# A change to a kernel

A Trainium2 kernel in raw Bass. Each change is traced through the code before it is run; then its result is given, and at the end why.

## The inputs

From the reference program:

~~~python
kernel_name = 'mk_prb_d2_jaxref_r4_4f7185'
~~~

The reference program's inputs, by name, type and shape:

~~~text
L0_attn_x: float32 [16, 512, 256]
L0_attn_Wq: float32 [1024, 256]
L0_attn_Wk: float32 [1024, 256]
L0_attn_Wv: float32 [1024, 256]
L0_attn_Wa: float32 [1024, 256]
L0_attn_ba: float32 [1024]
L0_attn_Wb: float32 [16, 256]
L0_attn_bb: float32 [16]
L0_attn_Wg: float32 [1024, 256]
L0_attn_Wo: float32 [256, 1024]
L0_attn_qcw: float32 [1024, 1, 4]
L0_attn_qcb: float32 [1024]
L0_attn_kcw: float32 [1024, 1, 4]
L0_attn_kcb: float32 [1024]
L0_attn_vcw: float32 [1024, 1, 4]
L0_attn_vcb: float32 [1024]
L0_attn_ln_w: float32 [64]
L0_attn_ln_b: float32 [64]
L0_ffn_W_base: float32 [256, 256]
L0_ffn_b_base: float32 [256]
L0_ffn_gate_W: float32 [10, 256]
L0_ffn_gate_b: float32 [10]
L0_ffn_lora_down: float32 [10, 4, 256]
L0_ffn_lora_up: float32 [10, 256, 4]
L1_attn_w_qkv: float32 [256, 768]
L1_attn_b_qkv: float32 [768]
L1_attn_w_out: float32 [256, 256]
L1_attn_b_out: float32 [256]
L1_ffn_kernel: float32 [256, 256]
L1_ffn_bias: float32 [256]
L1_ffn_a: float32 [256, 16]
L1_ffn_b: float32 [16, 256]
~~~

## The kernel

This version passes the check below. Parts that the changes do not touch are left out, as marked.

~~~python
import numpy as np
import concourse.bass as bass
from concourse import mybir
from contextlib import ExitStack
B, T, HID = 16, 512, 256
H, DK, DV, TAPS = 16, 64, 64, 4
HD = H * DV
C = 16
GB = 8
GROUPS = B // GB
P = GB * C
STEPS = (T // C) * GROUPS
HP = H // 2
MT = 3 * HD // 128
ROW = DV + C
SLOT = DV + 2 * C
E, R = 10, 4
ER = E * R
EPS = 1e-5
F1_USES, F2_USES = 10, 4
F_USES = F1_USES + F2_USES
F_BANKS = 2
# ... lines 23 to 29 stand in the diff
POOL_OPS = DECAY_OPS + 2 + 3 * SHARED_FROM + 2 * (C - SHARED_FROM)
RSQRT_OPS = 14
H1, D1 = 16, 16
NT = T // 128
PARTS = 3
PAIRS = [(q, k) for q in range(PARTS) for k in range(PARTS - q)]
ROWS = D1 * len(PAIRS)
QK_TILES = 2 * H1 // 8
RSQRT_MAGIC = float(0x5F3759DF)
ROUND = 1.5 * 2.0 ** 23
f32 = mybir.dt.float32
bf16 = mybir.dt.bfloat16
i32 = mybir.dt.int32
u32 = mybir.dt.uint32
ALU = mybir.AluOpType
ACT = mybir.ActivationFunctionType
AX = mybir.AxisListType
def due(value):
    return not isinstance(value, int) or value > 0
def held(engine, passed):
    engine.sem_inc(passed, 1)
def rsqrt_ops(nc, y, v, t, link):
    link(nc.vector.tensor_scalar(t.bitcast(i32), v.bitcast(i32), 1, None, ALU.logical_shift_right))
    link(nc.vector.tensor_scalar(y.bitcast(i32), t.bitcast(i32), -1.0, RSQRT_MAGIC, ALU.mult, ALU.add))
    for _ in range(3):
        link(nc.vector.tensor_tensor(t, y, y, ALU.mult))
        link(nc.vector.tensor_tensor(t, t, v, ALU.mult))
        link(nc.vector.tensor_scalar(t, t, -0.5, 1.5, ALU.mult, ALU.add))
        link(nc.vector.tensor_tensor(y, y, t, ALU.mult))
def dma_of(sems, n, g, ahead, each=16):
    return sems[(g + ahead) % GROUPS], each * (n + (g + ahead) // GROUPS + 1)
def slot_loop(engine, slot, first, last, loop):
    for s in range(first, loop[0]):
# ... lines 63 to 66 left out
    for s in range(loop[1] + 1, last + 1):
        slot(s, (s - s % 2) // 2, s % 2, s, s)
def layer0_recurrence(nc, ins, o_dram):
    def dram(name, shape):
        return nc.dram_tensor(name, shape, f32).ap()
    prod_dram = [dram(f"prod_dram{g}", [GB * 4, P, ROW]) for g in range(GROUPS)]
# ... lines 73 to 78 left out
    with ExitStack() as ctx:
        def sb(name, shape, dt=f32):
            return ctx.enter_context(nc.sbuf_tensor(name, shape, dt))
        def ps(name, shape):
            return ctx.enter_context(nc.psum_tensor(name, shape, f32))
        def sem(name):
            return ctx.enter_context(nc.semaphore(name))
# ... lines 86 to 97 left out
        y = sb("y", [128, MT, GB, TAPS - 1 + C])
        halo = sb("halo", [128, 2, MT, GB, TAPS - 1])
        z = sb("z", [128, MT, P])
        sg = sb("sg", [128, 2, HP, P])
        bt = sb("bt", [H, P])
        vt, at = (sg[:, i].rearrange("p h t -> p (h t)") for i in range(2))
        st = [sb(f"st{g}", [128, GB, HP, SLOT]) for g in range(GROUPS)]
        decay_or_prod = sb("decay_or_prod", [128, GB * HP * DV])
        db = decay_or_prod[:].rearrange("p (m i) -> p m i", i=DV)
        prod = decay_or_prod[:, 0:GB * 4 * ROW].rearrange("p (b c) -> p b c", b=GB)
        kp = sb("kp", [128, C, ROW])
        qp = sb("qp", [128, 2, C, ROW])
        vb = sb("vb", [128, 2, C, DV])
        ab = sb("ab", [128, 2, C, DV])
        nb = sb("nb", [128, 2, C])
        eb = sb("eb", [128, C, DV])
        acb = sb("acb", [128, DV])
        t2 = sb("t2", [128, C - 1, DV])
        pt2 = sb("pt2", [128, C, DV])
        share = sb("share", [128, len(SHARES), DV])
        kt = sb("kt", [P, 2, HD])
        xd = sb("xd", [P, H, 2, DV])
        norm_work = sb("norm_work", [P, 11])
        bst, mv, var, rs, rstmp = (norm_work[:, a:b] for a, b in ((0, 6), (6, 8), (8, 9), (9, 10), (10, 11)))
# ... lines 122 to 127 stand in the diff
        x_in = [sem(f"x_in{g}") for g in range(GROUPS)]
        xn_ready, norm_chain = sem("xn_ready"), sem("norm_chain")
        f_filled, f_freed = sem("f_filled"), sem("f_freed")
        p_filled, p_freed = sem("p_filled"), sem("p_freed")
        d_filled, d_freed = sem("d_filled"), sem("d_freed")
        keys_placed = sem("keys_placed")
        conv_chain, sg_ready, silu_done = sem("conv_chain"), sem("sg_ready"), sem("silu_done")
        halo_done, bneg_done = sem("halo_done"), sem("bneg_done")
        a_wr, beta_wr, v_wr, p_wr, qp_in, kp_in, vb_in, ab_in, nb_in, upd_wr, xd_in, dec_wr, db_in, o_wr = (
            [sem(f"{name}{g}") for g in range(GROUPS)] for name in
            ("a_wr", "beta_wr", "v_wr", "p_wr", "qp_in", "kp_in", "vb_in", "ab_in", "nb_in", "upd_wr", "xd_in",
# ... lines 139 to 144 stand in the diff
        def valid(lo, hi):
            return 0 <= lo and hi < STEPS
        def updates(lo, hi):
            return 0 <= lo and hi < STEPS - GROUPS
        @block.sync
        def _(sp):
            for tile, src in (
                (wqkv[:], ins["wqkv"].rearrange("(k p) n -> p k n", p=128)),
                (wa[:], ins["wa"].rearrange("(k p) n -> p k n", p=128)),
                (wbeta[:], ins["wbeta"].rearrange("(k p) n -> p k n", p=128)),
                (ba[:], ins["L0_attn_ba"].rearrange("(a n) -> a n", a=1)),
                (bb[:], ins["L0_attn_bb"].rearrange("(n a) -> n a", a=1)),
                (conv_w[:], ins["conv_w"]),
                (conv_b[:], ins["conv_b"]),
            ):
                sp.dma_start(tile, src).then_inc(consts_in, 16)
            def load_x(n, g):
                src = x[GB * g:GB * g + GB].rearrange("b (n t) c -> n b t c", t=C)
                sp.dma_start(xt[:], src[bass.ds(n, 1)]).then_inc(x_in[g], 16)
            def slot(s, n, g, lo, hi):
                o = 1 - g
                if valid(lo + 2, hi + 2):
                    if due(s + 2):
                        sp.wait_ge(xn_ready, s + 2)
                    held(sp, sp_passed)
                    load_x(n + 1, g)
                if updates(lo - 1, hi - 1):
# ... lines 172 to 176 left out
                    for par in range(2):
                        src = decay_dram[o].rearrange("(m two) i -> two m i", two=2)[par:par + 1]
                        sp.dma_start(db[64 * par:64 * par + 64], src.to_broadcast([64, GB * HP, DV])).then_inc(db_in[o], 16)
                    sp.wait_ge(solve_chain, SOLVE_OPS * (t + 1))
# ... lines 181 to 184 left out
                    sp.dma_start(upd_dram[o].rearrange("b h t i -> (b h) (t i)"), eb[:]).then_inc(upd_wr[o], 16)
# ... lines 186 to 193 left out
                if valid(lo, hi):
                    sp.wait_ge(*dma_of(p_wr, n, g, 0))
                    held(sp, sp_passed)
                    if due(SOLVE_OPS * s):
                        sp.wait_ge(solve_chain, SOLVE_OPS * s)
                        held(sp, sp_passed)
                    src = prod_dram[g].rearrange("m (h k r) c -> (m h) k r c", h=4, k=2)
                    sp.dma_start(kp[:], src[:, 0]).then_inc(kp_in[g], 16)
# ... lines 202 to 204 left out
                    sp.dma_start(qp[:, g], src[:, 1]).then_inc(qp_in[g], 16)
                if valid(lo + 1, hi + 1):
# ... lines 207 to 212 left out
                    sp.dma_start(vb[:, o], v_dram[o].rearrange("t b h i -> (b h) t i")).then_inc(vb_in[o], 16)
# ... lines 214 to 218 left out
                    sp.dma_start(nb[:, o], beta_dram[o].rearrange("b h t -> (b h) t")).then_inc(nb_in[o], 16)
                if updates(lo, hi):
# ... lines 221 to 226 left out
                if valid(lo - 1, hi - 1):
# ... lines 228 to 231 left out
                    sp.dma_start(dst[bass.ds(n - 1 + g, 1)].rearrange("o t b h i -> (o b h) t i"), qp[:, o, :, 0:DV]).then_inc(o_wr[o], 16)
                if lo == LAST:
# ... lines 234 to 237 left out
        def _(pool):
# ... lines 239 to 243 left out
            def slot(s, n, g, lo, hi):
                if not valid(lo, hi):
                    return
                base, made = POOL_OPS * s, [0]
                def link(ins, back=0):
                    made[0] += 1
                    ins.then_inc(pool_chain, 1)
                    pool.wait_ge(pool_chain, base + made[0] - back)
                pool.wait_ge(*dma_of(ab_in, n, g, 0))
                pool.wait_ge(*dma_of(nb_in, n, g, 0))
                if updates(lo - 1, hi - 1):
                    pool.wait_ge(*dma_of(upd_wr, n, g, -1))
                if due(SOLVE_OPS * s):
                    pool.wait_ge(solve_chain, SOLVE_OPS * s)
                held(pool, pool_passed)
                link(nc.gpsimd.tensor_copy(eb[:, C - 2, :], ab[:, g, C - 1, :]))
                for r in range(C - 3, -1, -1):
                    link(nc.gpsimd.tensor_tensor(eb[:, r, :], eb[:, r + 1, :], ab[:, g, r + 1, :], ALU.mult))
                if updates(lo - 1, hi - 1):
                    pool.wait_ge(*dma_of(dec_wr, n, g, -1))
                link(nc.gpsimd.tensor_tensor(acb[:], eb[:, 0, :], ab[:, g, 0, :], ALU.mult))
                link(nc.gpsimd.tensor_tensor(eb[:, 0:C - 1], eb[:, 0:C - 1],
                                             nb[:, g, 0:C - 1].unsqueeze(2).to_broadcast([128, C - 1, DV]), ALU.mult))
                held(pool, pool_passed)
                link(nc.gpsimd.tensor_copy(eb[:, C - 1, :], nb[:, g, C - 1:C].to_broadcast([128, DV])))
                pool.wait_ge(*dma_of(qp_in, n, g, 0))
                for r in range(C):
                    q = qp[:, g, r:C, 0:DV]
                    w = C - r
                    shared = r >= SHARED_FROM
                    link(nc.gpsimd.tensor_tensor(q, q, ab[:, g, r:r + 1, :].to_broadcast([128, w, DV]), ALU.mult), 0 if shared else 1)
                    if shared:
                        at_ = SHARES.index((r, r))
# ... lines 277 to 283 stand in the diff
                    link(nc.gpsimd.tensor_tensor(q, q, pt2[:, 0:w], ALU.add))
                assert made[0] == POOL_OPS
            slot_loop(pool, slot, FIRST, LAST, LOOP)
        @block.tensor
        def _(pe):
            pe.wait_ge(consts_in, 16 * 7)
            pe.wait_ge(ident_done, 2)
            pe.wait_ge(init_done, 1)
            def use(s, k):
                if due(F_USES * s + k - F_BANKS + 1):
                    pe.wait_ge(f_freed, F_USES * s + k - F_BANKS + 1)
                return f_bank[k % F_BANKS]
            def update(s, n, g):
                pe.wait_ge(f_freed, F_USES * s + F1_USES + 2)
                pe.wait_ge(*dma_of(xd_in, n, g, 0, 16 * GB))
                for u in range(8):
                    q, hh = u // 2, u % 2
                    if due(8 * s + u - 1):
                        pe.wait_ge(d_freed, 8 * s + u - 1)
                    for k in range(4):
                        for par in range(2):
                            h = 2 * (4 * hh + k) + par
                            mm = nc.tensor.matmul(d_bank[u % 2][64 * par:64 * par + 64, 128 * k:128 * k + 128],
                                                  kt[32 * q:32 * q + 32, g, DK * h:DK * h + DK],
# ... lines 308 to 316 left out
            def products(s, n, g):
                if due(8 * (s - 1)):
                    pe.wait_ge(d_freed, 8 * (s - 1))
                pe.wait_ge(silu_done, 3 * s + 1)
                pe.wait_ge(keys_placed, s + 1)
                for b in range(GB):
                    if due(8 * s + b - 1):
                        pe.wait_ge(p_freed, 8 * s + b - 1)
                    held(pe, pe_passed)
                    for hq in range(4):
                        for hpo in range(2):
                            for par in range(2):
                                at_ = 32 * (2 * hpo + par)
                                slot_ = st[g][64 * par:64 * par + 64, b, 2 * hq + hpo, :]
                                mm = nc.tensor.matmul(p_bank[b % 2][at_:at_ + 32, ROW * hq:ROW * hq + ROW],
                                                      slot_[:, DV:DV + 2 * C], slot_[:, 0:ROW], start=True, stop=True)
                    mm.then_inc(p_filled, 1)
            def front1(s, n, g):
                bank = use(s, 0)
                pe.wait_ge(xn_ready, s + 1)
                for k in range(2):
                    mm = nc.tensor.transpose(bank[:, 128 * k:128 * k + 128], xn[:, 128 * k:128 * k + 128], ident[:])
                mm.then_inc(f_filled, 1)
                pe.wait_ge(f_freed, F_USES * s + 1)
                for j in range(6):
                    bank = use(s, 1 + j)
                    for i in range(4):
                        m = 4 * j + i
                        for k in range(2):
                            mm = nc.tensor.matmul(bank[:, 128 * i:128 * i + 128], wqkv[:, k, 128 * m:128 * m + 128],
                                                  xnT[:, g, k, :], start=k == 0, stop=k == 1)
                    mm.then_inc(f_filled, 1)
                for j in range(2):
                    bank = use(s, 7 + j)
                    for k in range(2):
                        nc.tensor.matmul(bank[:], xnT[:, g, k, :], wa[:, k, 512 * j:512 * j + 512], start=k == 0, stop=False)
                    nc.tensor.matmul(bank[:], ones[:], ba[:, 512 * j:512 * j + 512], start=False, stop=True).then_inc(f_filled, 1)
                bank = use(s, 9)
                for k in range(2):
                    mm = nc.tensor.matmul(bank[0:H, 0:P], wbeta[:, k, :], xnT[:, g, k, :], start=k == 0, stop=k == 1)
                mm.then_inc(f_filled, 1)
            def slot(s, n, g, lo, hi):
                if updates(lo - 1, hi - 1):
                    update(s - 1, n - 1 + g, 1 - g)
                if valid(lo + 1, hi + 1):
                    front2(s + 1, n + g, 1 - g)
                    products(s + 1, n + g, 1 - g)
                if valid(lo + 2, hi + 2):
                    front1(s + 2, n + 1, g)
            slot_loop(pe, slot, FIRST, LAST, LOOP)
        @block.scalar
        def _(act):
# ... lines 369 to 371 left out
                return f_bank[k % F_BANKS]
            def sigmoids(s, n, g):
                if due(dma_of(v_wr, n, g, -1)[1]):
                    act.wait_ge(*dma_of(v_wr, n, g, -1))
                act.wait_ge(*dma_of(a_wr, n, g, 0))
                for j in range(3):
                    act.wait_ge(conv_chain, CONV_OPS * s + CONV_OPS // 3 * (j + 1))
                    if due(3 * s + j - 1):
                        act.wait_ge(silu_done, 3 * s + j - 1)
                    nc.scalar.activation(sg[:, j % 2], z[:, HP * j:HP * j + HP, :], ACT.Sigmoid,
                                         scale=float(DK) ** 0.5 if j == 1 else 1.0).then_inc(sg_ready, 1)
            def front2(s, n, g):
                act.wait_ge(silu_done, 3 * s + 2)
                if due(8 * (s - 1)):
                    act.wait_ge(p_filled, 8 * (s - 1))
                nc.scalar.activation(st[g][:, :, :, DV:DV + C], z[:, HP:2 * HP, :].rearrange("p h (b t) -> p b h t", b=GB),
                                     ACT.Copy).then_inc(keys_placed, 1)
                if due(8 * (s - 1)):
                    act.wait_ge(d_filled, 8 * (s - 1))
                for j in range(4):
                    bank = filled(s, F1_USES + j)
                    dst = kt[:, g] if j < 2 else vt
                    nc.scalar.activation(dst[:, 512 * (j % 2):512 * (j % 2) + 512], bank[:], ACT.Copy).then_inc(f_freed, 1)
                act.wait_ge(f_freed, F_USES * (s + 1))
# ... lines 396 to 404 stand in the diff
                        last = nc.scalar.activation(share[:, SHARES.index((r, t))], vb[:, g, r, :], ACT.Copy,
                                                    scale=qp[:, g, t, DV + r:DV + r + 1])
                    last.then_inc(shares_done, 1)
            def products(s, n, g):
                if due(dma_of(p_wr, n, g, -1)[1]):
                    act.wait_ge(*dma_of(p_wr, n, g, -1))
                for b in range(GB):
                    act.wait_ge(p_filled, 8 * s + b + 1)
                    nc.scalar.activation(prod[:, b, :], p_bank[b % 2][:, 0:4 * ROW], ACT.Copy).then_inc(p_freed, 1)
                act.wait_ge(p_freed, 8 * s + 8)
                if due(dma_of(qp_in, n, g, -2)[1]):
                    act.wait_ge(*dma_of(qp_in, n, g, -2))
                if due(dma_of(kp_in, n, g, -2)[1]):
                    act.wait_ge(*dma_of(kp_in, n, g, -2))
                act.dma_start(prod_dram[g].rearrange("m p c -> p m c"), prod.rearrange("p b (q c) -> p (b q) c", c=ROW)).then_inc(p_wr[g], 16)
            def front1(s, n, g):
                if due(3 * s):
                    act.wait_ge(silu_done, 3 * s)
                if due(F_USES * s):
                    act.wait_ge(f_filled, F_USES * s)
                nc.scalar.activation(y[:, :, :, 0:TAPS - 1], halo[:, g], ACT.Copy).then_inc(halo_done, 1)
                act.wait_ge(halo_done, s + 1)
                bank = filled(s, 0)
                nc.scalar.activation(xnT[:, g].rearrange("p k t -> p (k t)"), bank[:, 0:2 * P], ACT.Copy).then_inc(f_freed, 1)
                for j in range(6):
                    bank = filled(s, 1 + j)
                    now = bank[:].rearrange("p (m b t) -> p m b t", m=4, b=GB)
                    for i in range(4):
                        m = 4 * j + i
                        nc.scalar.activation(z[:, m, :], bank[:, 128 * i:128 * i + 128], ACT.Identity,
                                             bias=conv_b[:, m:m + 1], scale=conv_w[:, m, TAPS - 1:TAPS])
                    nc.scalar.activation(halo[:, g, 4 * j:4 * j + 4], now[:, :, :, C - TAPS + 1:], ACT.Copy)
                    nc.scalar.activation(y[:, 4 * j:4 * j + 4, :, TAPS - 1:], now, ACT.Copy).then_inc(f_freed, 1)
                for j in range(2):
                    bank = filled(s, 7 + j)
                    nc.scalar.activation(at[:, 512 * j:512 * j + 512], bank[:], ACT.Sigmoid).then_inc(f_freed, 1)
                act.wait_ge(f_freed, F_USES * s + 9)
                if due(dma_of(ab_in, n, g, -2)[1]):
                    act.wait_ge(*dma_of(ab_in, n, g, -2))
                act.dma_start(a_dram[g].rearrange("t b h i -> b t (h i)"), at).then_inc(a_wr[g], 16)
                bank = filled(s, 9)
                if due(dma_of(beta_wr, n, g, -1)[1]):
                    act.wait_ge(*dma_of(beta_wr, n, g, -1))
                nc.scalar.activation(bt[:], bank[0:H, 0:P], ACT.Sigmoid, bias=bb[:]).then_inc(f_freed, 1)
                act.wait_ge(f_freed, F_USES * s + 10)
                nc.scalar.activation(bt[:], bt[:], ACT.Copy, scale=-1.0).then_inc(bneg_done, 1)
                act.wait_ge(bneg_done, s + 1)
                if due(dma_of(nb_in, n, g, -2)[1]):
# ... lines 453 to 458 stand in the diff
                    products(s + 1, n + g, 1 - g)
                if valid(lo + 2, hi + 2):
                    front1(s + 2, n + 1, g)
                if valid(lo, hi):
                    shares(s, g, range(SHARED_FROM, C))
            slot_loop(act, slot, FIRST, LAST, LOOP)
        @block.vector
        def _(dve):
            for g in range(2):
                nc.vector.memset(st[g][:, :, :, 0:DV], 0.0)
            nc.vector.memset(xd[:], 0.0)
            nc.vector.memset(ones[:], 1.0)
            nc.vector.memset(halo[:], 0.0)
            dve.wait_ge(consts_in, 16 * 7)
            nc.vector.tensor_scalar(conv_w[:, HP:2 * HP, :], conv_w[:, HP:2 * HP, :], float(DK) ** -0.5, None, ALU.mult)
            nc.vector.tensor_scalar(conv_b[:, HP:2 * HP], conv_b[:, HP:2 * HP], float(DK) ** -0.5, None, ALU.mult).then_inc(init_done, 1)
            dve.wait_ge(init_done, 1)
            def conv(s, k):
                j, tap = k // (TAPS - 1), k % (TAPS - 1)
                dve.wait_ge(f_freed, F_USES * s + j + 2)
                for i in range(4):
                    m = 4 * j + i
                    if tap:
                        dve.wait_ge(conv_chain, CONV_OPS * s + 4 * k + i - 3)
                    zz = z[:, m, :].rearrange("p (b t) -> p b t", b=GB)
                    nc.vector.scalar_tensor_tensor(
                        out=zz, in0=y[:, m, :, tap:tap + C], scalar=conv_w[:, m, tap:tap + 1], in1=zz,
                        op0=ALU.mult, op1=ALU.add).then_inc(conv_chain, 1)
            def silu(s, g, j):
                if j == 0 and due(8 * (s - 1)):
# ... lines 489 to 491 left out
                if j == 0:
                    nc.vector.tensor_tensor(st[g][:, :, :, DV + C:DV + 2 * C], v.rearrange("p h (b t) -> p b h t", b=GB),
                                            sg[:, 0].rearrange("p h (b t) -> p b h t", b=GB),
                                            ALU.mult).then_inc(silu_done, 1)
                else:
                    nc.vector.tensor_tensor(v, v, sg[:, j % 2], ALU.mult).then_inc(silu_done, 1)
            def decay(s, n, g):
# ... lines 499 to 501 left out
                nc.vector.tensor_tensor(sv.rearrange("p b h i -> p (b h) i"), sv.rearrange("p b h i -> p (b h) i"), db[:],
                                        ALU.mult).then_inc(decayed, 1)
# ... lines 504 to 511 left out
            def norm(s, n, g, meanwhile):
                base, made = (3 + RSQRT_OPS) * s, [0]
                def link(ins):
                    made[0] += 1
                    ins.then_inc(norm_chain, 1)
                    meanwhile()
                    dve.wait_ge(norm_chain, base + made[0])
                dve.wait_ge(x_in[g], 16 * (n + 1))
                link(nc.vector.bn_stats(bst[:], xt[:]))
                held(dve, dve_passed)
                link(nc.vector.bn_aggr(mv[:], bst[:]))
                link(nc.vector.tensor_scalar(var[:], mv[:, 1:2], EPS, None, ALU.add))
                rsqrt_ops(nc, rs[:], var[:], rstmp[:], link)
                if due(F_USES * (s - 1) + 1):
                    dve.wait_ge(f_filled, F_USES * (s - 1) + 1)
                nc.vector.tensor_scalar(xn[:], xt[:], mv[:, 0:1], rs[:], ALU.subtract, ALU.mult).then_inc(xn_ready, 1)
            def solve(s, n, g, update):
                adds = ADDS_BEFORE
                base, made = SOLVE_OPS * s, [0]
                def link(ins, back=0):
                    made[0] += 1
                    ins.then_inc(solve_chain, 1)
                    dve.wait_ge(solve_chain, base + made[0] - back)
                dve.wait_ge(*dma_of(qp_in, n, g, 0))
                dve.wait_ge(*dma_of(kp_in, n, g, 0))
# ... lines 537 to 552 stand in the diff
                        if update:
                            state(s - 1, 1 - g, u)
                        adds += 1
                dve.wait_ge(pool_chain, POOL_OPS * s + DECAY_OPS + 2)
                dve.wait_ge(solve_chain, base + made[0])
                link(nc.vector.tensor_tensor(eb[:], vb[:, g], eb[:], ALU.mult))
                assert made[0] == SOLVE_OPS
            def slot(s, n, g, lo, hi):
                update, front = updates(lo - 1, hi - 1), valid(lo + 1, hi + 1)
                if front:
                    conv(s + 1, 0)
                    conv(s + 1, 1)
                taps = iter(range(2, TAP_GROUPS))
                def more_taps():
                    k = next(taps, None)
                    if k is not None and front:
                        conv(s + 1, k)
                if valid(lo + 2, hi + 2):
                    norm(s + 2, n + 1, g, more_taps)
                for _ in range(TAP_GROUPS):
                    more_taps()
                if front:
                    for j in range(3):
                        silu(s + 1, 1 - g, j)
                if update:
                    decay(s - 1, n - 1 + g, 1 - g)
                    for u in range(ADDS_BEFORE):
                        state(s - 1, 1 - g, u)
                if valid(lo, hi):
                    solve(s, n, g, update)
            slot_loop(dve, slot, FIRST, LAST, LOOP)
WORK_BANKS = 3
HALVES = 2 * NT
SCORES_IN = (4, 3, 3, 2, 2, 2, 0, 0)
# ... lines 587 to 589 left out
def scores_in(half):
    first = sum(SCORES_IN[:half])
    return range(first, first + SCORES_IN[half])
# ... lines 593 to 617 left out
class Turn:
    def __init__(self, b, attention, tiles):
        names = turn_uses(attention, tiles)
        self.place, count = {}, [0] * WORK_BANKS
        for n, name in enumerate(names):
# ... lines 623 to 625 left out
        first, full = ([len(turn_uses(*w)[k::WORK_BANKS]) for k in range(WORK_BANKS)] for w in ((False, True), (True, True)))
        self.before = [0] * WORK_BANKS if not attention else [first[k] + full[k] * b for k in range(WORK_BANKS)]
    def count(self, name):
        bank, n = self.place[name]
# ... lines 630 to 637 left out
def layer0_end_and_layer1(nc, ins, o_dram, out):
    x = ins["L0_attn_x"]
    part_dram = [nc.dram_tensor(f"part_dram{m}", [PARTS, D1, 8, T], bf16).ap() for m in range(QK_TILES)]
    with ExitStack() as ctx:
        def sb(name, shape, dt=f32):
            return ctx.enter_context(nc.sbuf_tensor(name, shape, dt))
        def ps(name, shape):
            return ctx.enter_context(nc.psum_tensor(name, shape, f32))
        def sem(name):
            return ctx.enter_context(nc.semaphore(name))
# ... lines 648 to 724 left out
        w_bank = [ps(f"w_bank{i}", [128, 512]) for i in range(WORK_BANKS)]
        e_bank = [ps(f"e_bank{i}", [128, 2, 512]) for i in range(2)]
        o_bank = ps("o_bank", [128, 512])
        consts_in, ident_done, init_done, init_chain, init_pe = map(
            sem, ("consts_in2", "ident_done2", "init_done2", "init_chain", "init_pe"))
        w_filled = [sem(f"w_filled{i}") for i in range(WORK_BANKS)]
        w_freed = [sem(f"w_freed{i}") for i in range(WORK_BANKS)]
        px_in, ot_in = [sem(f"px_in{i}") for i in range(2)], [sem(f"ot_in{i}") for i in range(2)]
        stat_chain, tile_ready, gate_chain, gates_tanh, normed, affine = map(
            sem, ("stat_chain", "tile_ready", "gate_chain", "gates_tanh", "normed", "affine"))
        affine_chain, og_done, pxb_done, x1b_done = map(sem, ("affine_chain", "og_done", "pxb_done", "x1b_done"))
        hw_ready, xn2_chain, xn2_ready, nmax_chain, nmax_ready = map(
            sem, ("hw_ready", "xn2_chain", "xn2_ready", "nmax_chain", "nmax_ready"))
        e_filled, e_freed, pv_done, oa_done, joined, rden_done = map(
            sem, ("e_filled", "e_freed", "pv_done", "oa_done", "joined", "rden_done"))
        part_chain, parts_ready, second_part = map(sem, ("part_chain", "parts_ready", "second_part"))
        first_part = sem("first_part")
        part_wr = [sem(f"part_wr{m}") for m in range(QK_TILES)]
        stack_in = [sem(f"stack_in{m}") for m in range(QK_TILES)]
        out_wr = [sem(f"out_wr{i}") for i in range(2)]
        out_done = sem("out_done")
        sp_passed, pe_passed, dve_passed = map(sem, ("sp_passed2", "pe_passed2", "dve_passed2"))
# ... lines 747 to 756 left out
        def _(sp):
# ... lines 758 to 761 left out
            def spread(a):
                return row(a).to_broadcast([128, HID])
            loads = (
# ... lines 765 to 767 left out
                (ln_w[:], row(ins["L0_attn_ln_w"]).to_broadcast([128, DV])),
                (ln_b[:], row(ins["L0_attn_ln_b"]).to_broadcast([128, DV])),
# ... lines 770 to 783 left out
            def read_stack(m, b):
# ... lines 785 to 788 left out
                for runs in (PARTS, PARTS - 1, 1):
                    rows = slice(row_, row_ + D1 * runs)
                    if m % 2 == 0:
                        src = part_dram[m][PARTS - runs:PARTS - runs + 1].to_broadcast([runs, D1, 8, T])
                        sp.dma_start(qs[rows, h:h + 8, :], src).then_inc(stack_in[m], 16)
                    else:
                        sp.dma_start(ks[rows, h:h + 8, :], part_dram[m][0:runs]).then_inc(stack_in[m], 16)
                    row_ += D1 * runs
            def body(b, turn, attention, tiles_, more):
# ... lines 798 to 803 left out
                if tiles_:
# ... lines 805 to 810 left out
                    for first in range(0, QK_TILES, 2):
                        for m in (first, first + 1):
                            write_parts(m, QK_TILES * (b + 1))
                        for m in (first, first + 1):
# ... lines 815 to 817 left out
        def _(pool):
# ... lines 819 to 823 left out
            def body(b, turn, attention, tiles_, more):
# ... lines 825 to 827 left out
                for j in range(NT):
# ... lines 829 to 835 left out
                    nc.gpsimd.tensor_tensor(o, o, ln_w[:].unsqueeze(1).to_broadcast([128, H, DV]), ALU.mult).then_inc(affine_chain, 1)
                    pool.wait_ge(affine_chain, t + 1)
                    nc.gpsimd.tensor_tensor(o, o, ln_b[:].unsqueeze(1).to_broadcast([128, H, DV]), ALU.add).then_inc(affine, 1)
# ... lines 839 to 1031 left out
        def _(act):
            act.wait_ge(init_done, 1)
            def body(b, turn, attention, tiles_, more):
# ... lines 1035 to 1041 left out
                def maxima(j):
                    for i in (2, 3):
                        bank, freed = place("max", j, i)
                        act.wait_ge(*filled("max", j, i))
                        nc.scalar.activation(qs[ROWS:ROWS + PARTS, 4 * j + i, :], bank[ROWS:ROWS + PARTS, :], ACT.Copy).then_inc(freed, 1)
# ... lines 1047 to 1052 left out
                def tile_rows(j):
                    bank, freed = place("xn", j)
                    act.wait_ge(*filled("xn", j))
                    nc.scalar.activation(xnT[:].rearrange("p k t -> p (k t)"), bank[:, 0:256], ACT.Copy).then_inc(freed, 1)
                def gates(j):
# ... lines 1058 to 1067 left out
                    nc.scalar.activation(lh[:], bank[:, 0:E + ER], ACT.Copy).then_inc(freed, 1)
                def norm_heads(j, quarter):
# ... lines 1070 to 1072 left out
                    for h in range(4 * quarter, 4 * quarter + 4):
                        last = nc.scalar.activation(o[:, h, :], o[:, h, :], ACT.Identity, bias=nmr[:, h:h + 1], scale=rs[:, h + 1:h + 2])
                    if quarter == 3:
                        last.then_inc(normed, 1)
# ... lines 1077 to 1080 left out
                def gated(j):
                    bank, freed = place("lora", j)
                    act.wait_ge(*filled("lora", j))
                    nc.scalar.activation(hwT[0:ER, :], bank[0:ER, 0:128], ACT.Copy).then_inc(freed, 1)
                    for h in range(2):
                        bank, freed = place("og", j, h)
                        act.wait_ge(*filled("og", j, h))
                        nc.scalar.activation(ogT[:, 4 * h:4 * h + 4].rearrange("p m t -> p (m t)"), bank[:], ACT.Copy).then_inc(freed, 1)
                if attention:
                    maxima(0)
                for j in range(NT):
# ... lines 1092 to 1105 left out
                    if attention:
                        act.wait_ge(pv_done, NT * (NT * b + j + 1))
                        nc.scalar.activation(oa[:], o_bank[:], ACT.Copy).then_inc(oa_done, 1)
                        if j + 1 < NT:
                            maxima(j + 1)
                if tiles_:
                    for k in range(2):
                        bank, freed = place("xn2", k)
                        act.wait_ge(*filled("xn2", k))
                        nc.scalar.activation(xn2T[:, k, :], bank[:], ACT.Copy).then_inc(freed, 1)
                    def second(m):
                        act.wait_ge(part_chain, QK_TILES * bt + m + 1)
                        nc.scalar.activation(parts[:, m, 1, :], left[:, m], ACT.Copy).then_inc(second_part, 1)
# ... lines 1119 to 1127 left out
                if attention:
                    for t in range(NT // 2):
                        bank, freed = place("joined", t)
                        act.wait_ge(*filled("joined", t))
                        nc.scalar.activation(aoT[:, :, 256 * t:256 * t + 256].rearrange("p k (i q) -> p i k q", i=2),
                                             bank[:].rearrange("p (i k q) -> p i k q", i=2, k=2), ACT.Copy).then_inc(freed, 1)
# ... lines 1134 to 1140 left out
        def _(dve):
# ... lines 1142 to 1152 left out
            start(nc.vector.tensor_scalar(scale[:, 0:1], w_bank[1][:, 0:1], 1.0 / 7.0, None, ALU.mult))
            start(nc.vector.reciprocal(scale[:, 1:2], scale[:, 0:1]))
            start(nc.vector.tensor_scalar(wffn[:], kern[:], scale[:, 1:2], None, ALU.mult))
            start(nc.vector.tensor_scalar(wffn[:], wffn[:], ROUND, None, ALU.add))
            start(nc.vector.tensor_scalar(wffn[:], wffn[:], ROUND, -8.0, ALU.subtract, ALU.max))
            start(nc.vector.tensor_scalar(wffn[:], wffn[:], 7.0, scale[:, 0:1], ALU.min, ALU.mult))
# ... lines 1159 to 1161 left out
            start(nc.vector.tensor_scalar(ln_w[:], ln_w[:], 0.5, None, ALU.mult))
            start(nc.vector.tensor_scalar(ln_b[:], ln_b[:], 0.5, None, ALU.mult))
            start(nc.vector.tensor_scalar(lup[:], lup[:], 1.0 / R, None, ALU.mult))
# ... lines 1165 to 1177 left out
                def link(ins_):
                    made[0] += 1
                    ins_.then_inc(sem_, 1)
                    dve.wait_ge(sem_, base + made[0])
                return link
            def body(b, turn, attention, tiles_, more):
# ... lines 1184 to 1198 left out
                def maxima(j):
# ... lines 1200 to 1203 left out
                    link(nc.vector.tensor_tensor(nleft[:], nmax[:], npart[:, :, 0], ALU.subtract))
                    link(nc.vector.tensor_copy(npart[:, :, 1], nleft[:]))
                    nc.vector.tensor_tensor(npart[:, :, 2], nleft[:], npart[:, :, 1], ALU.subtract).then_inc(nmax_ready, 1)
# ... lines 1207 to 1211 left out
                def join(j):
# ... lines 1213 to 1217 left out
                    nc.vector.tensor_tensor(ao[:, :, 4 * j:4 * j + 4, :], o[:, :, 0:D1].rearrange("p (t i) d -> p t i d", t=NT),
                                            rden[:].rearrange("p (t i) -> p t i", t=NT).unsqueeze(3).to_broadcast([128, NT, 4, D1]),
                                            ALU.mult).then_inc(freed, 1)
                    dve.wait_ge(*emptied("heads", j))
                    dve.sem_inc(joined, 1)
                def stats(bt, j):
# ... lines 1224 to 1233 left out
                    for h in range(H):
                        last = nc.vector.bn_stats(bst[:, h, :], ot[:, j % 2, h, :])
                    link(last)
                    link(nc.vector.tensor_tensor(m2[:], bst[:, 0:H, 1], bst[:, 0:H, 4], ALU.add))
                    link(nc.vector.tensor_tensor(dm[:], bst[:, 0:H, 1], bst[:, 0:H, 4], ALU.subtract))
                    link(nc.vector.tensor_tensor(dm[:], dm[:], dm[:], ALU.mult))
                    link(nc.vector.tensor_tensor(vs[:], bst[:, 0:H, 2], bst[:, 0:H, 5], ALU.add))
                    link(nc.vector.scalar_tensor_tensor(out=vs[:], in0=dm[:], scalar=DV / 4.0, in1=vs[:], op0=ALU.mult, op1=ALU.add))
                    link(nc.vector.tensor_scalar(var[:, 1:], vs[:], 1.0 / DV, EPS, ALU.mult, ALU.add))
                    rsqrt_ops(nc, rs[:], var[:], rstmp[:], link)
                    nc.vector.scalar_tensor_tensor(out=nmr[:], in0=m2[:], scalar=-0.5, in1=rs[:, 1:], op0=ALU.mult, op1=ALU.mult)
                    nc.vector.tensor_scalar(xn[:], px[:, j % 2], mv[:, 0:1], rs[:, 0:1], ALU.subtract, ALU.mult).then_inc(tile_ready, 1)
                def experts(j):
# ... lines 1247 to 1254 left out
                    link(nc.vector.tensor_tensor(dtop[:], top[:, 1:2], top[:, 0:1], ALU.subtract))
                def expert_weights(j):
# ... lines 1257 to 1259 left out
                    link(nc.vector.tensor_scalar(topw[:], topt[:], 0.5, 0.5, ALU.mult, ALU.add))
                    link(nc.vector.tensor_scalar(wexp[:, 0], iota[:], topf[:, 0:1], topw[:, 0:1], ALU.is_equal, ALU.mult))
                    link(nc.vector.tensor_scalar(wexp[:, 1], iota[:], topf[:, 1:2], topw[:, 1:2], ALU.is_equal, ALU.mult))
                    link(nc.vector.tensor_tensor(wexp[:, 0], wexp[:, 0], wexp[:, 1], ALU.add))
                    nc.vector.tensor_tensor(hw[:].rearrange("p (e r) -> p e r", r=R), lh[:, E:].rearrange("p (e r) -> p e r", r=R),
                                            wexp[:, 0].unsqueeze(2).to_broadcast([128, E, R]), ALU.mult).then_inc(hw_ready, 1)
                def gate(j):
# ... lines 1267 to 1270 left out
                    nc.vector.scalar_tensor_tensor(out=o, in0=gl[:], scalar=1.0, in1=o, op0=ALU.add, op1=ALU.mult).then_inc(og_done, 1)
# ... lines 1272 to 1283 left out
                def project(use, t):
                    bank, freed = place(use, t)
                    dve.wait_ge(*filled(use, t))
                    if use == "v":
                        nc.vector.tensor_tensor(v[:, 2 * t:2 * t + 2, :, 0:D1], bank[:].rearrange("p (t h d) -> p t h d", t=2, d=D1),
                                                bv[:].rearrange("p (h d) -> p h d", d=D1).unsqueeze(1).to_broadcast([128, 2, H1, D1]),
# ... lines 1290 to 1323 left out
                if tiles_:
# ... lines 1325 to 1327 left out
                    for t in range(NT):
                        nc.vector.tensor_scalar(xn2[:, t, :], x1[:, t, :], mv2[:, t, 0:1], rs2[:, t:t + 1], ALU.subtract, ALU.mult).then_inc(xn2_ready, 1)
# ... lines 1330 to 1333 left out
                if tiles_:
                    for m in range(QK_TILES):
# ... lines 1336 to 1340 left out
                        nc.vector.scalar_tensor_tensor(out=left[:, m], in0=bank[:], scalar=bqk[:, m:m + 1], in1=parts[:, m, 0, :],
                                                       op0=ALU.add, op1=ALU.subtract).then_inc(freed, 1)
# ... lines 1343 to 1345 left out
                        nc.vector.tensor_tensor(parts[:, m, 2, :], left[:, m], parts[:, m, 1, :], ALU.subtract).then_inc(parts_ready, 1)
# ... lines 1347 to 1392 left out
~~~

## The check

Each version is built for the chip and then run in the instruction-level simulator with its race detector on. The run must end, and the outputs must be finite and agree with the reference within bounds. A version can fail by a data race, a semaphore race, a deadlock, NaN or inf, wrong values, a read of memory that it has not written, or a refusal by the build. The simulator fills memory that was never written with NaN and refuses most reads of bytes that still belong to an earlier tile.

## Change 1, to the kernel above

~~~diff
--- before.py
+++ after.py
@@ -23,7 +23,10 @@
 CONV_OPS = MT * (TAPS - 1)
 SHARED_FROM = 11
 SHARES = [(r, t) for r in range(SHARED_FROM, C) for t in range(r, C)]
-SOLVE_OPS = 2 + C + 3 * (C - 1) + 1
+DOT_BLOCKS = ((0, 4), (4, 9), (9, 15))
+SOLVE_OPS = 1 + len(DOT_BLOCKS) + C + 3 * (C - 1) + 1
+def solved(r):
+    return 2 + 4 * r + 1 + min(max(r - 1, 0), len(DOT_BLOCKS) - 1)
 ADDS_BEFORE, ADDS_PER_ROW = 2, 2
 TAP_GROUPS = 6 * (TAPS - 1)
 DECAY_OPS = C
@@ -122,6 +125,7 @@
         p_bank = [ps(f"p_bank{i}", [128, 512]) for i in range(2)]
         f_bank = [ps(f"f_bank{i}", [128, 512]) for i in range(F_BANKS)]
         d_bank = [ps(f"d_bank{i}", [128, 512]) for i in range(2)]
+        rows_bank = ps("rows_bank", [128, C, DV])
         consts_in = sem("consts_in")
         ident_done = sem("ident_done")
         init_done = sem("init_done")
@@ -139,6 +143,7 @@
              "dec_wr", "db_in", "o_wr"))
         solve_chain, pool_chain = sem("solve_chain"), sem("pool_chain")
         decayed, shares_done = sem("decayed"), sem("shares_done")
+        rows_in = sem("rows_in")
         sp_passed, pool_passed, pe_passed, dve_passed = map(sem, ("sp_passed", "pool_passed", "pe_passed", "dve_passed"))
         FIRST, LOOP, LAST = -2, (4, STEPS - 5), STEPS
         block = ctx.enter_context(nc.Block())
@@ -277,7 +282,7 @@
                         pool.wait_ge(shares_done, (C - SHARED_FROM) * s + r - SHARED_FROM + 1)
                         link(nc.gpsimd.tensor_tensor(q, q, share[:, at_:at_ + w], ALU.add))
                         continue
-                    pool.wait_ge(solve_chain, SOLVE_OPS * s + 2 + 4 * r + 1)
+                    pool.wait_ge(solve_chain, SOLVE_OPS * s + solved(r))
                     link(nc.gpsimd.tensor_tensor(
                         pt2[:, 0:w], qp[:, g, r:C, DV + r:DV + r + 1].to_broadcast([128, w, DV]),
                         vb[:, g, r:r + 1, :].to_broadcast([128, w, DV]), ALU.mult))
@@ -396,9 +401,14 @@
                 if due(dma_of(vb_in, n, g, -2)[1]):
                     act.wait_ge(*dma_of(vb_in, n, g, -2))
                 act.dma_start(v_dram[g].rearrange("t b h i -> b t (h i)"), vt).then_inc(v_wr[g], 16)
+            def seed_rows(s, n, g):
+                act.wait_ge(*dma_of(kp_in, n, g, 0))
+                if due(SOLVE_OPS * s):
+                    act.wait_ge(solve_chain, SOLVE_OPS * s)
+                nc.scalar.activation(rows_bank[:, 1:C], kp[:, 1:C, 0:DV], ACT.Copy).then_inc(rows_in, 1)
             def shares(s, g, tokens):
                 for r in tokens:
-                    act.wait_ge(solve_chain, SOLVE_OPS * s + 2 + 4 * r + 1)
+                    act.wait_ge(solve_chain, SOLVE_OPS * s + solved(r))
                     if r == SHARED_FROM and due(POOL_OPS * s):
                         act.wait_ge(pool_chain, POOL_OPS * s)
                     for t in range(r, C):
@@ -453,6 +463,8 @@
                     act.wait_ge(*dma_of(nb_in, n, g, -2))
                 act.dma_start(beta_dram[g].rearrange("b h t -> h b t"), bt[:].rearrange("h (b t) -> h b t", b=GB)).then_inc(beta_wr[g], 16)
             def slot(s, n, g, lo, hi):
+                if valid(lo, hi):
+                    seed_rows(s, n, g)
                 if valid(lo + 1, hi + 1):
                     sigmoids(s + 1, n + g, 1 - g)
                     front2(s + 1, n + g, 1 - g)
@@ -537,16 +549,30 @@
                 dve.wait_ge(*dma_of(vb_in, n, g, 0))
                 dve.wait_ge(*dma_of(ab_in, n, g, 0))
                 dve.wait_ge(*dma_of(nb_in, n, g, 0))
-                for dots in (qp[:, g, :, DV:ROW], kp[:, :, DV:ROW]):
-                    link(nc.vector.tensor_tensor(dots, dots, nb[:, g:g + 1, :].to_broadcast([128, C, C]), ALU.mult))
+                def dots_of(i):
+                    first, end = DOT_BLOCKS[i]
+                    return rows_bank[:, i, 0:(C - 1 - first) * (end - first)].rearrange("p (t r) -> p t r", r=end - first)
+                def place_dots(i, back):
+                    first, end = DOT_BLOCKS[i]
+                    link(nc.vector.tensor_tensor(dots_of(i), kp[:, first + 1:C, DV + first:DV + end],
+                                                 nb[:, g:g + 1, first:end].to_broadcast([128, C - 1 - first, end - first]), ALU.mult), back)
+                dots = qp[:, g, :, DV:ROW]
+                link(nc.vector.tensor_tensor(dots, dots, nb[:, g:g + 1, :].to_broadcast([128, C, C]), ALU.mult), 1)
+                dve.wait_ge(rows_in, s + 1)
+                place_dots(0, 1)
                 for r in range(C):
                     w = C - 1 - r
-                    rows = kp[:, r + 1:C, 0:DV]
-                    link(nc.vector.tensor_tensor(vb[:, g, r, :], kp[:, r, 0:DV], vb[:, g, r, :], ALU.subtract), 1)
+                    rows = rows_bank[:, r + 1:C, :]
+                    if 1 < r <= len(DOT_BLOCKS):
+                        place_dots(r - 1, 1)
+                    reached = kp[:, 0, 0:DV] if r == 0 else rows_bank[:, r, :]
+                    link(nc.vector.tensor_tensor(vb[:, g, r, :], reached, vb[:, g, r, :], ALU.subtract), 1)
                     if w:
+                        i, (first, end) = next((i, b) for i, b in enumerate(DOT_BLOCKS) if b[0] <= r < b[1])
+                        column = dots_of(i)[:, r - first:, r - first:r - first + 1]
                         link(nc.vector.tensor_tensor(rows, rows, ab[:, g, r:r + 1, :].to_broadcast([128, w, DV]), ALU.mult), 1)
                         link(nc.vector.tensor_tensor(
-                            t2[:, 0:w], kp[:, r + 1:C, DV + r:DV + r + 1].to_broadcast([128, w, DV]),
+                            t2[:, 0:w], column.to_broadcast([128, w, DV]),
                             vb[:, g, r:r + 1, :].to_broadcast([128, w, DV]), ALU.mult))
                         link(nc.vector.tensor_tensor(rows, rows, t2[:, 0:w], ALU.add))
                     for u in range(adds, min(adds + ADDS_PER_ROW, 8)):
~~~

### Trace

1. The diff, hunk by hunk.
- Constants: `DOT_BLOCKS` is new. `SOLVE_OPS` goes from 2+16+45+1 = 64 to 1+3+16+45+1 = 66. `solved(r)` is new.
- `rows_bank`: new PSUM tensor, [128, 16, 64] fp32.
- `rows_in`: new semaphore.
- Pool: the wait on `solve_chain` uses `solved(r)`.
- ScalarE: `seed_rows` copies `kp[:, 1:C, 0:DV]` to `rows_bank[:, 1:C]`. `shares` waits with `solved(r)`.
- ScalarE `slot`: `seed_rows(s, n, g)` comes first.
- VectorE `solve`: scaled key dots go to rows 0, 1 and 2 of `rows_bank`. The rows are updated in PSUM. The back values change.

2. PSUM space. `p_bank`, `f_bank` and `d_bank` take 2+2+2 banks. `rows_bank` is 16·64·4 = 4096 bytes, two banks: rows 0-7 and rows 8-15. In bytes: 6·2048 + 4096 = 16384, exactly the 16 KiB of a partition. It is allocated after six whole banks, so it starts on a bank edge. Any PSUM tensor in omitted lines 86-97 is not visible; the printed ones fit.

3. Operand legality. The Trainium skill, "PSUM — Partial Sum Buffer", allows a VectorE instruction at most one tensor input from PSUM, and 4-byte writes only.
- `place_dots`: inputs `kp` and `nb` in SBUF, fp32 output in PSUM.
- Subtract: `reached` in PSUM, `vb` in SBUF.
- `rows*ab`, `column*vb`, `rows+t2`: one PSUM input each.
- `rows` and the ScalarE copy (960 values) span both banks. The Trainium skill, "Advanced Engine Details and Errata", says trn2 can read several banks in one instruction. It does not state this for writes there, which leaves a small build risk.
- Pool touches no PSUM.

4. Block sizes and who occupies each row. Block 0: 15·4 = 60 values in row 0. Block 1: 11·5 = 55 in row 1. Block 2: 6·6 = 36 in row 2. All fit in 64.
Is a row overwritten while live? Row 1 is last read by the subtract at r=1, and `place_dots(1, 1)` runs at r=2. Row 2 is last read by the subtract at r=2, and block 2 is placed at r=3. `rows` at r=2 covers 3..15 and at r=3 covers 4..15, so neither reaches a placed block. Row 0 is never seeded, and r=0 reads `kp[:, 0, 0:DV]`; only its first 60 written values are read.

5. Column indices. `dots_of(i)` index t stands for token first+1+t. The slice `[r - first:]` starts at token r+1 and has C-1-r = w entries.
- r=0: block 0, tokens 1..15, column 0.
- r=5: block 1, t from 1, tokens 6..15, w=10, column 1, that is `kp[..., DV+5]·nb[5]`.
- r=14: block 2, t from 5, token 15, w=1, column 5, key 14.
These are the old values. Block 1 is first read at r=4 and block 2 at r=9, both after placement.

6. Op numbering on `solve_chain`, relative to base.
Op 1: qp dots. Op 2: block 0. r=0: ops 3-6. r=1: 7-10. r=2: place 11, subtract 12, 13-15. r=3: place 16, subtract 17, 18-20. r=4: subtract 21. From there the subtract is 4r+5; r=14 gives 61-64, r=15 gives 65, and the final op is 66, equal to `SOLVE_OPS`.
`solved`: r=0 → 3, r=1 → 7, r=2 → 12, r=3 → 15+2 = 17, r=4 → 19+2 = 21, r=15 → 63+2 = 65. Every value lands on the subtract that writes `vb[:, g, r]`.

7. Same-engine order under the new back values. After op k with back 1 the engine waits for k-1; with back 0 it waits for k.
- After op 1: waits base. After op 2: waits base+1, so the qp dots are complete.
- Op 3 reads `kp` row 0 and `vb`, and does not touch op 2's output. After it: waits 2.
- Op 4 updates rows 1..15; after it: waits 3.
- Op 5 reads block 0 (op 2, done) and `vb[0]` (op 3, done). After it: waits 5. Op 6 follows with 4 and 5 complete; waits 6.
- Op 11 overwrites row 1, last read by op 7; the wait for 10 precedes it. After 11: waits 10. Op 12 reads row 2, written by op 10, and is disjoint from row 1. After 12: waits 11.
- Op 16 overwrites row 2, read by op 12; the wait for 15 precedes it.
- Op 13 overwrites nothing that op 12 reads: op 12 reads row 2, op 13 rows 3..15.
Pool and ScalarE read the qp dots after count 3 or more. Only VectorE increments the chain and op 3 is issued after the wait for op 1, so op 1 is complete.

8. ScalarE against VectorE on `rows_bank`. A bank collision needs overlap in time. `seed_rows(s)` waits `solve_chain >= 66·s`, the end of solve s-1, whose last PSUM access is op 65. VectorE waits `rows_in >= s + 1` before op 2, its first access. For s=0: no chain wait, `rows_in` 1. For s=63: chain 4158, `rows_in` 64. TensorE never names `rows_bank`. The two engines alternate strictly.

9. New reader of `kp`. ScalarE waits `dma_of(kp_in, n, g, 0)` = 16(n+1) on `kp_in[g]`, the value VectorE also waits on. The next load of `kp` waits `solve_chain >= 66(s+1)`, which follows op 2, which follows `rows_in`, so the copy has finished reading. Could `kp_in[g]` rise again before ScalarE's wait? The load for s+2 needs solve s+1, which needs the seed of s+1, later on ScalarE's queue than this wait. `rows_in` likewise cannot reach s+2 before solve s ends.

10. Deadlock. ScalarE now blocks at the head of slot s on two things.
- Solve s-1 ending. It needs seed s-1 (earlier), pool's decay ops of s-1, and `state` work from update s-2. Pool of s-2 needs ScalarE's `shares(s-2)`, earlier. `update(s-2)` on TensorE waits `f_freed` from ScalarE's `front2(s-2)`, slot s-3. ScalarE already waited for `solved(15)` of s-1 in `shares` at the end of its slot s-1, so only op 66 is new; it waits on pool op 18 of s-1, which needs no ScalarE work of slot s.
- The `kp` load in SP slot s. Before it, SP waits `xn_ready >= s+2` (norm s+1, VectorE slot s-1), `solve_chain` to the end of solve t, pool work of s-1, and `p_wr` from ScalarE's `products(s)` in slot s-1. The lines 172-193 are partly left out. They precede the `db` load into `decay_or_prod`, which shares bytes with `prod`; the printed waits there concern earlier slots, and `products(s+1)` comes later on ScalarE without SP's printed lines waiting on it before `kp`.
On VectorE, slot s needs `sigmoids(s+1)` before `silu`, which ScalarE reaches after the seed; the seed needs nothing from VectorE slot s, since norm s+2 feeds `xn_ready` s+3, awaited by SP only in slot s+1. No printed cycle forms.

11. Neighbours and loop form. The `rows_in` wait in `solve` directly follows the chain wait and precedes an engine instruction. `seed_rows` has two waits then the activation. In the hardware loop `s` is an expression, and `due` returns true for it. No wait was removed with the old `for dots` loop other than its links, replaced in step 7.

12. Weighing. Counts agree, indices reproduce the old arithmetic, and each PSUM row is dead before reuse. The riskiest new access is ScalarE's write to `rows_bank[:, 1:C]` against VectorE's use of both banks, closed by `act.wait_ge(solve_chain, SOLVE_OPS * s)` and `dve.wait_ge(rows_in, s + 1)`. Residual risks: a refusal over two-bank writes or full PSUM, and a cycle through omitted SP waits. The forecast is a pass.

Verdict before the run: it passes the check (chance of passing: 77 in 100).

### Result

The version passed the check. It also gave the right result on a Trainium2 chip.

## Why change 1 passed

A near version failed with a data race:

~~~text
PsumBankConflict: PSUM bank conflict (core 0): Activation READ(e_rows) and the earlier DVE WRITE(e_rows) both use PSUM bank 6, partitions 0-31, and nothing orders them: the earlier instruction is DVE instruction #217 and engine Activation is only synchronized with DVE instructions through #214.
Prior Instruction I-7756 : DVE TensorTensor wait:S[solve_chain]>=5 out=[dt.float32@e_rows_set+64:[[1024, 128], [1, 960]]] in=[dt.float32@e_rows_set+64:[[1024, 128], [1, 960]], dt.float32@t2_set:[[960, 128], [1, 960]]] op=AluOpType.add  update:S[solve_chain]++1
[cut]
~~~

From that version to this one (the hunks that bear on the fault; 7 others are left out):

~~~diff
--- before.py
+++ after.py
@@ -123,5 +126,5 @@
         f_bank = [ps(f"f_bank{i}", [128, 512]) for i in range(F_BANKS)]
         d_bank = [ps(f"d_bank{i}", [128, 512]) for i in range(2)]
-        e_rows = ps("e_rows", [128, C, DV])
+        rows_bank = ps("rows_bank", [128, C, DV])
         consts_in = sem("consts_in")
         ident_done = sem("ident_done")
@@ -280,5 +283,5 @@
                         link(nc.gpsimd.tensor_tensor(q, q, share[:, at_:at_ + w], ALU.add))
                         continue
-                    pool.wait_ge(e_copied, SHARED_FROM * s + r + 1)
+                    pool.wait_ge(solve_chain, SOLVE_OPS * s + solved(r))
                     link(nc.gpsimd.tensor_tensor(
                         pt2[:, 0:w], qp[:, g, r:C, DV + r:DV + r + 1].to_broadcast([128, w, DV]),
@@ -403,26 +406,18 @@
                 if due(SOLVE_OPS * s):
                     act.wait_ge(solve_chain, SOLVE_OPS * s)
-                    act.wait_ge(e_copied, SHARED_FROM * s)
-                    act.wait_ge(shares_done, (C - SHARED_FROM) * s)
-                nc.scalar.activation(e_rows[:], kp[:, :, 0:DV], ACT.Copy).then_inc(rows_in, 1)
-            def copies(s, g, tokens):
-                for r in tokens:
-                    act.wait_ge(solve_chain, SOLVE_OPS * s + 2 + 4 * r + 1)
-                    nc.scalar.activation(vb[:, g, r, :], e_rows[:, r, :], ACT.Copy).then_inc(e_copied, 1)
+                nc.scalar.activation(rows_bank[:, 1:C], kp[:, 1:C, 0:DV], ACT.Copy).then_inc(rows_in, 1)
             def shares(s, g, tokens):
                 for r in tokens:
-                    act.wait_ge(solve_chain, SOLVE_OPS * s + 2 + 4 * r + 1)
+                    act.wait_ge(solve_chain, SOLVE_OPS * s + solved(r))
                     if r == SHARED_FROM and due(POOL_OPS * s):
                         act.wait_ge(pool_chain, POOL_OPS * s)
                     for t in range(r, C):
-                        last = nc.scalar.activation(share[:, SHARES.index((r, t))], e_rows[:, r, :], ACT.Copy,
+                        last = nc.scalar.activation(share[:, SHARES.index((r, t))], vb[:, g, r, :], ACT.Copy,
                                                     scale=qp[:, g, t, DV + r:DV + r + 1])
                     last.then_inc(shares_done, 1)
-            def products(s, n, g, meanwhile):
+            def products(s, n, g):
                 if due(dma_of(p_wr, n, g, -1)[1]):
                     act.wait_ge(*dma_of(p_wr, n, g, -1))
                 for b in range(GB):
-                    if b % 2 == 0:
-                        meanwhile(3 + b // 2)
                     act.wait_ge(p_filled, 8 * s + b + 1)
                     nc.scalar.activation(prod[:, b, :], p_bank[b % 2][:, 0:4 * ROW], ACT.Copy).then_inc(p_freed, 1)
@@ -562,16 +550,29 @@
                 dve.wait_ge(*dma_of(ab_in, n, g, 0))
                 dve.wait_ge(*dma_of(nb_in, n, g, 0))
+                def dots_of(i):
+                    first, end = DOT_BLOCKS[i]
+                    return rows_bank[:, i, 0:(C - 1 - first) * (end - first)].rearrange("p (t r) -> p t r", r=end - first)
+                def place_dots(i, back):
+                    first, end = DOT_BLOCKS[i]
+                    link(nc.vector.tensor_tensor(dots_of(i), kp[:, first + 1:C, DV + first:DV + end],
+                                                 nb[:, g:g + 1, first:end].to_broadcast([128, C - 1 - first, end - first]), ALU.mult), back)
+                dots = qp[:, g, :, DV:ROW]
+                link(nc.vector.tensor_tensor(dots, dots, nb[:, g:g + 1, :].to_broadcast([128, C, C]), ALU.mult), 1)
                 dve.wait_ge(rows_in, s + 1)
-                for dots in (qp[:, g, :, DV:ROW], kp[:, :, DV:ROW]):
-                    link(nc.vector.tensor_tensor(dots, dots, nb[:, g:g + 1, :].to_broadcast([128, C, C]), ALU.mult))
+                place_dots(0, 1)
                 for r in range(C):
                     w = C - 1 - r
-                    rows = e_rows[:, r + 1:C, :]
-                    link(nc.vector.tensor_tensor(e_rows[:, r, :], e_rows[:, r, :], vb[:, g, r, :], ALU.subtract), 1)
+                    rows = rows_bank[:, r + 1:C, :]
+                    if 1 < r <= len(DOT_BLOCKS):
+                        place_dots(r - 1, 1)
+                    reached = kp[:, 0, 0:DV] if r == 0 else rows_bank[:, r, :]
+                    link(nc.vector.tensor_tensor(vb[:, g, r, :], reached, vb[:, g, r, :], ALU.subtract), 1)
                     if w:
+                        i, (first, end) = next((i, b) for i, b in enumerate(DOT_BLOCKS) if b[0] <= r < b[1])
+                        column = dots_of(i)[:, r - first:, r - first:r - first + 1]
                         link(nc.vector.tensor_tensor(rows, rows, ab[:, g, r:r + 1, :].to_broadcast([128, w, DV]), ALU.mult), 1)
                         link(nc.vector.tensor_tensor(
-                            t2[:, 0:w], kp[:, r + 1:C, DV + r:DV + r + 1].to_broadcast([128, w, DV]),
-                            e_rows[:, r:r + 1, :].to_broadcast([128, w, DV]), ALU.mult))
+                            t2[:, 0:w], column.to_broadcast([128, w, DV]),
+                            vb[:, g, r:r + 1, :].to_broadcast([128, w, DV]), ALU.mult))
                         link(nc.vector.tensor_tensor(rows, rows, t2[:, 0:w], ALU.add))
                     for u in range(adds, min(adds + ADDS_PER_ROW, 8)):
~~~

The deciding rule is in the Trainium skill, "PSUM — Partial Sum Buffer": two engines may not use one bank × quadrant at once, even at different addresses. The message applies the same rule.

The near version kept solved rows in `e_rows`, and ScalarE's `copies` read `e_rows[:, r, :]` after `solve_chain >= SOLVE_OPS * s + 2 + 4 * r + 1`, which is 3 at s=0, r=0. I-7756 waits for 5 and writes 960 values from offset 64: the add on rows 1..15, op 6. The gap from #214 to #217 equals that from op 3 to op 6. The part of the message shown names an Activation read of `e_rows` but does not print that instruction; it is likely the copy of row 0. Its bytes are disjoint from rows 1..7 but share bank 6. No chip run of that version is shown.

That add remains here, on `rows_bank`. The subtract now writes `vb[:, g, r, :]` in SBUF, `copies` is gone, and `shares` and Pool read `vb` after `solved(r)`. ScalarE's only access to `rows_bank` is the copy in `seed_rows`. It follows `act.wait_ge(solve_chain, SOLVE_OPS * s)`, the end of the previous 66-op solve, and VectorE waits `dve.wait_ge(rows_in, s + 1)` before `place_dots(0, 1)`, its first access. The two engines never hold those banks together.

The trace in hindsight. The forecast was right. Step 8 decided it, with the two waits around `seed_rows`; the counts of step 6 (3, 7, 12, 17, 21, 65, total 66) and 4158 recount correctly.

Step 10 says of the left-out SP lines "They precede the `db` load": only lines 172 to 176 do; 181 to 184 and 186 to 193 follow it. Its "pool work of s-1" also rested on left-out lines, and step 2 could not see lines 86 to 97.

The result settles the open doubts: the full PSUM and the two-bank writes built, no cycle formed, and the chip run gave the right result.

To carry over. When a change moves a buffer that VectorE updates row by row into PSUM, list every other engine's access to it and check that each is ordered against all VectorE accesses to the same bank, not only against the write of the row it needs.
